# A change to a kernel

A Trainium2 kernel in raw Bass. Each change is traced through the code before it is run; then its result is given, and at the end why.

## The inputs

From the reference program:

~~~python
kernel_name = 'mk_conv_preact_d2_conv_nchw256_r4_c5e8cd'
~~~

The reference program's inputs, by name, type and shape:

~~~text
x: float32 [32, 64, 28, 28]
L0_conv_w1: float32 [256, 64, 3, 3]
L0_conv_bn1_scale: float32 [256]
L0_conv_bn1_bias: float32 [256]
L0_conv_bn1_mean: float32 [256]
L0_conv_bn1_var: float32 [256]
L0_conv_w2: float32 [256, 64, 3, 3]
L0_conv_bn2_scale: float32 [256]
L0_conv_bn2_bias: float32 [256]
L0_conv_bn2_mean: float32 [256]
L0_conv_bn2_var: float32 [256]
L0_conv_lambdas: float32 [4]
L1_conv_masks: float32 [8, 128, 128]
L1_conv_conv_w: float32 [1, 3, 7, 7]
L1_conv_in_gamma: float32 [64]
L1_conv_in_beta: float32 [64]
~~~

## The kernel

This version passes the check below. Parts that the changes do not touch are left out, as marked.

~~~python
from contextlib import ExitStack
import numpy as np
import concourse.bass as bass
from concourse import mybir
ALU = mybir.AluOpType
ACT = mybir.ActivationFunctionType
AX_X = mybir.AxisListType.X
F32 = mybir.dt.float32
BF16 = mybir.dt.bfloat16
F16 = mybir.dt.float16
P = 128
B, C, H, W = 32, 64, 28, 28
# ... lines 13 to 18 stand in the diff
PAD = (H + 2) * PW
KS = 9
CH = 4
CP = CH * W
NJ = H // CH
MB, MH, MW = 8, 128, 128
KW = 7
NCH = 3
EPS = 1e-5
ROUND = 1.5 * 2.0 ** 23
IMG = 2046.0
GATE = 1024.0
BASE = 1324.0
MID = 144.0 / GATE
REACH = 600.0
# ... lines 34 to 42 stand in the diff
K_RW = K_SEL + 64
K_N = K_RW + CH * CP
Q_SCALE, Q_BIAS, Q_MEAN, Q_VAR, Q_LAM, Q_GAMMA, Q_BETA, Q_N = 0, 4, 8, 12, 16, 18, 19, 20
CLEARED = 5
BIG = 1024
LOW = 512 - HALF
AT_GROUP = 496
AT_ATT = 392
def wait(eng, sem, count):
    if count > 0:
        eng.wait_ge(sem, count)
def has(t):
    return 0 <= t < NT
def build(nc, x, w1, w2, par, scale1, masks, band_w, cst, out):
# ... lines 57 to 62 left out
    with ctx:
        def sb(name, shape, dt):
            return ctx.enter_context(nc.sbuf_tensor(name, shape, dt))
        def sem(name):
            return ctx.enter_context(nc.semaphore(name))
        X = sb("X", [P, NT, HW], F32)
        o = sb("o", [P, NT, HW], F32)
        signs = sb("signs", [P, HW], F16)
        E = sb("E", [P, 2, PAD], F16)
        round1 = sb("round1", [P, HW], F32)
        first = sb("first", [P, 2, HW], F16)
        round2 = sb("round2", [P, 2, HW], F16)
        gate0 = sb("gate0", [P, 2, HW], F16)
        S2 = sb("S2", [P, 2, 2, PAD], F16)
# ... lines 77 to 103 left out
        w2t = sb("w2t", [P, 9, 2 * 64], F16)
        wa = sb("wa", [P, 2, 2, 3, 64], BF16)
        join_w = sb("join_w", [P, P], F16)
        half_w = sb("half_w", [P, P], F16)
        cs = sb("cs", [P, K_N], F32)
        band = sb("band", [CP, NCH * 3 * CH, W], F32)
        prm = sb("prm", [P, Q_N], F32)
# ... lines 111 to 113 left out
        shf = sb("shf", [P, 4], F32)
# ... lines 115 to 118 left out
        thr = sb("thr", [P, 2], F32)
        flip_row = sb("flip_row", [P, P], F16)
        flip_col = sb("flip_col", [P, 2], F32)
# ... lines 122 to 125 left out
        kap = sb("kap", [P, 2], F32)
        kaps = sb("kaps", [P, 1], F32)
        beta = sb("beta", [P, 1], F32)
# ... lines 129 to 131 left out
        warm = sb("warm", [P, HALF], F16)
        idle = sb("idle", [P, 4], F32)
        mh = sb("mh", [MW, MB, H], F32)
        mhw = sb("mhw", [CP, MB + 2, NJ], F32)
        mlo = sb("mlo", [CP, MB, NJ], F32)
        mT = sb("mT", [CP, B, NJ], F32)
        mR = sb("mR", [CP, 2, CP], F32)
        def late(t, n, rows=P):
            return o[0:rows, :, :].rearrange("p t n -> p (t n)")[:, t * HW:t * HW + n]
# ... lines 141 to 147 stand in the diff
        big = [ctx.enter_context(nc.psum_tensor(f"big{i}", [P, BIG], F32)) for i in range(3)]
        small = [ctx.enter_context(nc.psum_tensor(f"small{i}", [P, 512], F32)) for i in range(2)]
        SLOT = {"c2_0": 0, "c1_1": 0, "c1_0": 1, "y": 1, "c2_1": 2, "join": 2}
# ... lines 151 to 166 stand in the diff
            sem(n) for n in ("w2_signs", "w2_sums", "w2_flips", "w2_ready", "col_read"))
        cleared, prep, prep_pow, bn1_ready = sem("cleared"), sem("prep"), sem("prep_pow"), sem("bn1_ready")
        parts_ready, mix_ready, beta_ready, beta_sum = (
            sem(n) for n in ("parts_ready", "mix_ready", "beta_ready", "beta_sum"))
        mask_h, mask_hs, mask_hw, mask_mix, mask_turned, mask_rows = (
            sem(n) for n in ("mask_h", "mask_hs", "mask_hw", "mask_mix", "mask_turned", "mask_rows"))
        mask_stored, half_ready, mix_prep = sem("mask_stored"), sem("half_ready"), sem("mix_prep")
        stats = [sem(f"stats{i}") for i in range(3)]
        local = [sem(f"local{i}") for i in range(3)]
        group1, group2 = sem("group1"), sem("group2")
        mean1, mean2 = sem("mean1"), sem("mean2")
        steps1, steps2 = sem("steps1"), sem("steps2")
        var1, var2 = sem("var1"), sem("var2")
        rstd1, rstd2, shift2 = sem("rstd1"), sem("rstd2"), sem("shift2")
        bias1, shift1, square1 = sem("bias1"), sem("shift1"), sem("square1")
        signed, joined, packed = sem("signed"), sem("joined"), sem("packed")
        conv1_done, rounded1, whole1, parted1 = sem("conv1_done"), sem("rounded1"), sem("whole1"), sem("parted1")
        gated0, gated = sem("gated0"), sem("gated")
        conv2_done, rounded2, whole2, split = sem("conv2_done"), sem("rounded2"), sem("whole2"), sem("split")
# ... lines 186 to 207 left out
        def _(sp):
# ... lines 209 to 218 left out
            def store_attention(t):
                if has(t) and t % 2:
                    sp.wait_ge(sigm, t // 2 + 1)
                    sp.dma_start(a_group[t // 2], att_s[:, :]).then_inc(att_stored, 16)
            def load_attention(t):
                if not has(t):
                    return
                sp.wait_ge(att_stored, (t // 2 + 1) * 16)
                wait(sp, o_ready, t - 1)
                for i in range(2):
                    sp.dma_start(att_b[64 * i:64 * i + 64, t % 2, :],
                                 a_dram[t * 2 + i].partition_broadcast(64)).then_inc(att_bc[t % 2], 16)
            def store_out(t):
                if not has(t):
                    return
                if t < POOL_SUMS:
                    sp.wait_ge(fin_added, t + 1)
                else:
# ... lines 237 to 246 stand in the diff
            load_x(3)
            sp.dma_start(band[:, :, :], band_w).then_inc(band_in, 16)
            for t in range(4, NT):
                load_x(t)
            for g in range(2):
                sp.wait_ge(mask_rows, g + 1)
                sp.dma_start(m_dram.rearrange("(g b) (j n) -> g (b j) n", g=2, n=CP)[g], mR[:, g, :])\
                  .then_inc(mask_stored, 16)
            sp.wait_ge(mask_stored, 32)
# ... lines 256 to 268 left out
            sp.wait_ge(stored, NT * 16)
        @block.gpsimd
        def _(pool):
            def clear_borders():
                flat = S2[:, :, :, :].rearrange("p a q n -> p (a q) n")
                inside = flat[:, :, 2 * PW - 1:2 * PW + 1]
                sides = bass.AP(inside.tensor, inside.offset, [list(inside.ap[0]), list(inside.ap[1]),
                                                               [PW, H - 1], [1, 2]])
                pool.memset(flat[:, :, 0:PW + 1], 0.0).then_inc(cleared, 1)
# ... lines 278 to 296 stand in the diff
                then(pool.tensor_tensor(rest[:, 0, :], alpha_s[:, :], part[:, 0, :], ALU.subtract))
# ... lines 298 to 303 stand in the diff
                    for r in range(2):
                        for n in range(3):
                            pool.tensor_scalar(wa[:, i, r, n, :], cs[:, K_SEL:K_SEL + 64], part[:, n, r:r + 1],
                                               -2.0 * GATE if i else 2.0, ALU.mult, ALU.mult).then_inc(mix_ready, 1)
            def power1(n):
                a, z = BATCHES[n]
                pool.wait_ge(var1, n + 1)
                pool.tensor_tensor(r1[:, a:z], ve1[:, a:z], mhalf[:, 0:z - a], ALU.pow).then_inc(rstd1, 1)
            def make_bias1(n):
                a, z = BATCHES[n]
                pool.wait_ge(beta_ready, 1)
                pool.wait_ge(rstd1, n + 1)
                pool.tensor_tensor(nmr1[:, a:z], nm1[:, a:z], r1[:, a:z], ALU.mult).then_inc(shift1, 1)
                pool.wait_ge(shift1, n + 1)
                pool.tensor_scalar(b1[:, a:z], nmr1[:, a:z], beta[:, :], None, ALU.add).then_inc(bias1, 1)
# ... lines 319 to 345 left out
            def scale3(t):
# ... lines 347 to 354 left out
                pool.tensor_tensor(nsc3[:, one], r3[:, one], ng5[:, :], ALU.mult).then_inc(nscale3, 1)
                pool.wait_ge(nscale3, t + 1)
                pool.tensor_scalar(bi3[:, one], mv[:, 2, t, 0:1], nsc3[:, one], g5[:, 1:2], ALU.mult, ALU.add)\
                    .then_inc(scale3_ready, 1)
                pool.tensor_scalar(sc3[:, one], nsc3[:, one], -1.0, None, ALU.mult).then_inc(scale3_ready, 1)
            def last_sum(t):
                if has(t):
                    pool.wait_ge(fin_relu, t + 1)
                    pool.tensor_tensor(o[:, t, :], o[:, t, :], X[:, t, :], ALU.add).then_inc(fin_added, 1)
            pool.memset(mhalf[:, :], -0.5).then_inc(half_ready, 1)
            pool.memset(E[:, :, :], 0.0).then_inc(cleared, 1)
            pool.wait_ge(half_ready, 1)
            pool.wait_ge(prep, 1)
# ... lines 368 to 381 stand in the diff
                last_sum(k - 7)
                scale3(k - 6)
                if k in BATCH_STEP:
                    power1(BATCH_STEP[k])
                    make_bias1(BATCH_STEP[k])
                power2(k - 1)
# ... lines 388 to 405 left out
        def _(act):
            def sign_x(t):
                if not has(t):
                    return
                act.wait_ge(mean1, batch(t) + 1)
                wait(act, joined, t)
                act.activation(signs[:, :], X[:, t, :], ACT.Sign, bias=nm1[:, t:t + 1]).then_inc(signed, 1)
            def pack_signs(t):
                if not has(t):
                    return
                if t == 0:
# ... lines 417 to 432 stand in the diff
                    return
                act.wait_ge(conv2_done, t * 2 + hh + 1)
                wait(act, whole2, t * 2 + hh - 1)
                wait(act, split, t * 2 + hh - 1)
                act.activation(round2[:, hh, :], sums(f"c2_{hh}"), ACT.Copy, bias=BASE - MID).then_inc(rounded2, 1)
            def move_back(t, hh):
                if not has(t):
                    return
                act.wait_ge(rounded2, t * 2 + hh + 1)
                wait(act, y_done, (t - 2) * 2 + hh + 1)
                act.activation(RD[:, t % 2, hh, 0, :], round2[:, hh, :], ACT.Copy, bias=-BASE).then_inc(whole2, 1)
# ... lines 444 to 449 left out
            def normalise2(t):
                if has(t):
                    act.wait_ge(shift2, t + 1)
                    act.activation(o[:, t, :], X[:, t, :], ACT.Identity, bias=nmr2[:, t:t + 1],
                                   scale=r2[:, t:t + 1]).then_inc(norm2, 1)
            def sigmoid(t):
                if has(t) and t % 2:
                    act.wait_ge(att_done, t // 2 + 1)
                    wait(act, att_stored, t // 2 * 16)
                    act.activation(att_s[:, :], small[0][0:4 * NJ, AT_ATT:AT_ATT + CP], ACT.Sigmoid).then_inc(sigm, 1)
            def repeat_picks():
                act.wait_ge(cst_rest, 16)
                act.activation(picks[:, :, :], cs[0:4 * NJ, K_ID:K_ID + 4 * NJ].unsqueeze(2)
                               .to_broadcast([4 * NJ, 4 * NJ, 64]), ACT.Copy).then_inc(picks_ready, 1)
            def last_relu(t):
                if has(t):
                    act.wait_ge(scale3_ready, 2 * t + 2)
                    act.activation(o[:, t, :], o[:, t, :], ACT.Relu, bias=bi3[:, t:t + 1],
                                   scale=sc3[:, t:t + 1]).then_inc(fin_relu, 1)
            def sign_w1(q):
                act.wait_ge(w1_in[q], 16)
# ... lines 471 to 491 stand in the diff
                move_back(k, 0)
                if has(k + 1):
                    round_sums1(k + 1, 0)
                sigmoid(k - 3)
                round_sums2(k, 1)
                move_back(k, 1)
                if has(k + 1):
                    round_sums1(k + 1, 1)
                sign_x(k + 2)
# ... lines 501 to 515 left out
        def _(dve):
# ... lines 517 to 521 left out
            def stats_x(t):
                if has(t):
                    dve.wait_ge(x_in[t], 16)
                    stats_of(t, 0, X[:, t, :])
# ... lines 526 to 536 left out
            def group_terms(n, a, z, nm, ve, mean, chain, count, var):
                ps = group_at(n, z - a).rearrange("p (t m) -> p m t", m=2)
                dve.tensor_scalar(nm[:, a:z], ps[:, 0, :], -1.0, None, ALU.mult).then_inc(mean, 1)
                dve.tensor_scalar(veps[:, n, a:z], ps[:, 1, :], EPS, None, ALU.add).then_inc(chain, 1)
                dve.tensor_tensor(dm[:, n, a:z], mv[:, n, a:z, 0], ps[:, 0, :], ALU.subtract).then_inc(chain, 1)
                dve.wait_ge(chain, 2 * count)
                if z - a == 1:
                    dve.scalar_tensor_tensor(ve[:, a:z], dm[:, n, a:z], dm[:, n, a:z], veps[:, n, a:z],
                                             ALU.mult, ALU.add).then_inc(var, 1)
                    return
                dve.tensor_tensor(dm2[:, a:z], dm[:, n, a:z], dm[:, n, a:z], ALU.mult).then_inc(square1, 1)
                dve.wait_ge(square1, count - 2)
                dve.tensor_tensor(ve[:, a:z], dm2[:, a:z], veps[:, n, a:z], ALU.add).then_inc(var, 1)
            def terms1(n):
                dve.wait_ge(group1, n + 1)
                group_terms(0, *BATCHES[n], nm1, ve1, mean1, steps1, n + 1, var1)
            def terms2(t):
                if has(t):
# ... lines 555 to 571 stand in the diff
                    wait(dve, y_done, (t - 2) * 2 + hh + 1)
                    dve.scalar_tensor_tensor(RD[:, t % 2, hh, 1, :], round2[:, hh, :], BASE, sums(f"c2_{hh}"),
                                             ALU.subtract, ALU.subtract).then_inc(split, 1)
            def finish_block(t):
                if has(t):
                    dve.wait_ge(y_done, 2 * t + 2)
                    dve.wait_ge(rstd1, batch(t) + 1)
                    wait(dve, x1_ready, t - 1)
                    dve.scalar_tensor_tensor(acc0[:, t % 2, :], X[:, t, :], r1[:, t:t + 1], sums("y"),
                                             ALU.mult, ALU.add).then_inc(y_added, 1)
            def add_x(t):
                dve.wait_ge(block_relu, t + 1)
                dve.wait_ge(x1_ready, t)
                dve.tensor_tensor(X[:, t, :], X[:, t, :], acc0[:, t % 2, :], ALU.add).then_inc(x1_ready, 1)
# ... lines 586 to 590 left out
            def reduce_chunks(t, n):
# ... lines 592 to 596 left out
                ps = small[1 - n % 2][0:CP, 0:nj * (P + 2)].rearrange("p (j m) -> p j m", m=P + 2)
                dst = [red[:, t // 2 % 2, c, 1 + j0:1 + j0 + nj, 2 * (t % 2):2 * (t % 2) + 2] for c in range(2)]
# ... lines 599 to 601 left out
            def attend_last(t):
                dve.wait_ge(att_spread, t - POOL_ATTENDS + 1)
                dve.tensor_tensor(o[:, t, :], o[:, t, :], big[t % 2][:, LOW:LOW + HW], ALU.mult).then_inc(o_last, 1)
            def last_sum(t):
                dve.wait_ge(fin_relu, t + 1)
                dve.tensor_tensor(o[:, t, :], o[:, t, :], X[:, t, :], ALU.add).then_inc(fin_last, 1)
            n_prep = [0]
            def link(ins):
                n_prep[0] += 1
                ins.then_inc(prep, 1)
                dve.wait_ge(prep, n_prep[0])
            def scales():
                dve.wait_ge(prep_pow, 1)
                link(dve.tensor_tensor(inv[:, :], prm[:, Q_SCALE:Q_SCALE + 4], rs[:, :], ALU.mult))
# ... lines 616 to 628 stand in the diff
                link(dve.tensor_scalar(at_near[:, :], at_near[:, :], 0.0, None, ALU.is_gt))
                link(dve.scalar_tensor_tensor(thr[:, :], near[:, :], 0.5, at_near[:, :], ALU.add, ALU.subtract))
            def sign_weights(q):
                dve.wait_ge(scale_sign, 1)
                dve.wait_ge(w1_signs, q + 1)
# ... lines 634 to 682 stand in the diff
            dve.memset(half_w[64:P, 64:P], 1.0).then_inc(half_ones, 1)
            dve.wait_ge(par_in, 16)
            dve.tensor_scalar(pv[:, :], prm[:, Q_VAR:Q_VAR + 4], EPS, None, ALU.add).then_inc(prep, 1)
            n_prep[0] += 1
            stats_x(0)
            scales()
# ... lines 689 to 728 stand in the diff
                    stats_x(t)
            stats_o(10)
            add_x(15)
            stats_x1(15)
            reduce_chunks(14, 0)
            terms2(15)
# ... lines 735 to 748 left out
        def _(pe):
            def group_1(n):
                a, z = BATCHES[n]
                pe.wait_ge(local[0], z)
                wait(pe, var1, n)
                if n >= 3:
                    wait(pe, pooled, 3 * (a - 4))
                pe.matmul(group_at(0, z - a), cs[:, K_PAIR:K_PAIR + P],
                          mv[:, 0, a:z, :].rearrange("p t m -> p (t m)"), start=True, stop=True).then_inc(group1, 1)
            def group_2(t):
                if not has(t):
                    return
                pe.wait_ge(local[1], t + 1)
                wait(pe, pooled, 3 * t - 4)
                wait(pe, sigm, (t - 1) // 2)
                pe.matmul(group_at(1), cs[:, K_PAIR:K_PAIR + P], mv[:, 1, t, :], start=True, stop=True)\
                  .then_inc(group2, 1)
            def join(t):
# ... lines 767 to 775 stand in the diff
                at = (row0 + dy) * PW + dx
                return bass.AP(src.tensor, src.offset + at, [list(src.ap[0]), [PW, RH], [1, W]])
            def conv1(t, q):
# ... lines 779 to 787 stand in the diff
                                       w1t[64 * hh:64 * hh + 64, q, s, :],
                                       window(RH * hh, s // 3, s % 3, E[64 * hh:64 * hh + 64, t % 2, :]),
# ... lines 790 to 800 stand in the diff
                                           w2t[64 * r:64 * r + 64, s, 64 * q:64 * q + 64],
                                           window(RH * hh, s // 3, s % 3, S2[64 * r:64 * r + 64, t % 2, q, :]),
                                           start=(s == 0), stop=(s == 8))
                mm.then_inc(conv2_done, 1)
            def mix(t, hh):
                if not has(t):
                    return
                pe.wait_ge(split, 2 * t + hh + 1)
                if has(t + 1):
                    pe.wait_ge(gated, 2 * t + 3)
                pe.wait_ge(whole2, 2 * t + hh + 1)
                if t == 0 and hh == 0:
                    pe.wait_ge(mix_ready, 12)
                at = LOW + HALF * hh
                for m in range(6):
                    r, n = m // 3, m % 3
                    for i in range(2):
                        mm = pe.matmul(big[SLOT["y"]][64 * i:64 * i + 64, at:at + HALF], wa[:, i, r, n, :],
# ... lines 819 to 821 left out
            def turn(t, n):
# ... lines 823 to 833 left out
                for j in range(3 * n, min(3 * n + 3, NJ)):
                    at = (j - 3 * n) * (P + 2)
                    mm = pe.matmul(small[1 - n % 2][0:CP, at:at + P + 2], o[:, t, CP * j:CP * (j + 1)],
                                   cs[:, K_ID:K_ID + P + 2], start=True, stop=True)
                mm.then_inc(turned, 1)
            def attention(t):
# ... lines 840 to 845 left out
                for m in range(9):
                    c, dj = m // 3, m % 3
                    mm = pe.matmul(small[0][0:4 * NJ, AT_ATT:AT_ATT + CP],
# ... lines 849 to 852 left out
            def keep_clock(n, bank):
                for _ in range(n):
                    pe.matmul(bank[:, LOW:512], warm[:, 0:P], warm[:, :], start=True, stop=True)
            def spread_attention(t):
# ... lines 857 to 860 left out
                for at in range(0, HW, CP):
                    row = at // CP * 4 + 2 * (t % 2)
                    for a, b in ((at, min(at + CP, HALF)), (max(at, HALF), at + CP)):
                        if a < b:
                            mm = pe.matmul(big[t % 2][:, LOW + a:LOW + b],
                                           picks[:, row:row + 2, :].rearrange("p r c -> p (r c)"),
                                           att_s[:, a - at:b - at], start=True, stop=True)
# ... lines 868 to 874 stand in the diff
                mm.then_inc(mask_h, 1)
            def resize_mask_w():
                pe.wait_ge(mask_hs, 1)
                pe.wait_ge(cst_rest, 16)
                pe.wait_ge(var1, 3)
                for k in range(CH):
                    mm = pe.matmul(small[1][0:CP, 0:MB * NJ], cs[:, K_RW + CP * k:K_RW + CP * (k + 1)],
# ... lines 882 to 888 stand in the diff
                                   mT[:, 16 * g:16 * g + 16, :].rearrange("p b j -> p (b j)"),
                                   cs[0:CP, K_ID:K_ID + CP], start=True, stop=True)
                mm.then_inc(mask_turned, 1)
# ... lines 892 to 902 stand in the diff
                                       start=(s == 0), stop=(s == 8))
                mm.then_inc(w2_sums, 1)
# ... lines 905 to 933 stand in the diff
                    group_1(BATCH_STEP[k])
# ... lines 935 to 956 stand in the diff
            attention(13)
            for n in range(3):
                turn(14, n)
            pe.wait_ge(split, 2 * NT)
            keep_clock(8, big[2])
            group_2(15)
            keep_clock(10, big[2])
            for n in range(3):
                turn(15, n)
            keep_clock(3, big[2])
            attention(15)
            keep_clock(2, big[2])
            for t in range(POOL_ATTENDS, NT):
                spread_attention(t)
def resize_weights(n_in, n_out):
# ... lines 972 to 974 left out
    at = (np.arange(n_out, dtype=f) + f(0.5)) * inv - f(0.5)
    w = np.maximum(f(0), f(1) - np.abs(at[None, :] - np.arange(n_in, dtype=f)[:, None]) / kernel)
    return (w / w.sum(axis=0, keepdims=True)).astype(f)
def constants():
    cst = np.zeros((P, K_N), np.float32)
# ... lines 980 to 991 left out
def kernel(x, L0_conv_w1, L0_conv_bn1_scale, L0_conv_bn1_bias, L0_conv_bn1_mean, L0_conv_bn1_var, L0_conv_w2,
# ... lines 993 to 998 left out
    w2 = np.asarray(L0_conv_w2).reshape(2, 2, 64, C, 9)
    w2_l = np.ascontiguousarray(w2.transpose(1, 3, 4, 0, 2)).reshape(P, 2 * 9 * 64)
    prm = np.zeros((P, Q_N), np.float32)
    for at, one, two in ((Q_SCALE, L0_conv_bn1_scale, L0_conv_bn2_scale), (Q_BIAS, L0_conv_bn1_bias, L0_conv_bn2_bias),
                         (Q_MEAN, L0_conv_bn1_mean, L0_conv_bn2_mean), (Q_VAR, L0_conv_bn1_var, L0_conv_bn2_var)):
# ... lines 1004 to 1006 left out
    prm[:, Q_GAMMA] = np.tile(np.asarray(L1_conv_in_gamma), 2)
    prm[:, Q_BETA] = np.tile(np.asarray(L1_conv_in_beta), 2)
# ... lines 1009 to 1031 left out
~~~

## The check

Each version is built for the chip and then run in the instruction-level simulator with its race detector on. The run must end, and the outputs must be finite and agree with the reference within bounds. A version can fail by a data race, a semaphore race, a deadlock, NaN or inf, wrong values, a read of memory that it has not written, or a refusal by the build. The simulator fills memory that was never written with NaN and refuses most reads of bytes that still belong to an earlier tile.

## Change 1, to the kernel above

~~~diff
--- before.py
+++ after.py
@@ -13,6 +13,7 @@
 HW = H * W
 HALF = HW // 2
 RH = H // 2
+TOP = RH + 1
 NT = B // 2
 G = 4
 PW = W + 2
@@ -34,9 +35,9 @@
 SELECTED = 5.0
 K_PAIR = 0
 K_JOIN = K_PAIR + P
-K_RH = K_JOIN + P
-K_FIRST = K_RH + H
-K_ID = K_FIRST
+K_FIRST = K_JOIN + P
+K_RH = K_FIRST
+K_ID = K_RH + H
 K_MEAN = K_ID + P
 K_FOLD = K_MEAN + 2
 K_SEL = K_FOLD + P
@@ -141,7 +142,9 @@
         w1f = late(4, 2 * KS * P).rearrange("p (q n) -> p q n", q=2)
         w2f = late(7, 2 * 9 * 64)
         mfull = late(9, MB * MW, MH).rearrange("p (b w) -> p b w", w=MW)
-        scale_f = late(15, 2 * P)
+        scale_row = sb("scale_row", [1, 2 * P], F32)
+        row_s = sb("row_s", [1, 2 * P], F16)
+        ones_row = sb("ones_row", [1, P], F16)
         w1s = sb("w1s", [P, 2, KS, P], F16)
         scale_s = sb("scale_s", [P, 2 * P], F16)
         w2s = sb("w2s", [P, 9, 2 * 64], F16)
@@ -151,16 +154,20 @@
         def sums(name, first_half=0, halves=2):
             at = LOW + HALF * first_half
             return big[SLOT[name]][:, at:at + halves * HALF]
-        def inside(padded):
-            at = padded[:, PW + 1:PW + 1 + (H - 1) * PW + W]
-            return bass.AP(at.tensor, at.offset, [list(at.ap[0]), [PW, H], [1, W]])
+        def c1(t, q):
+            return "c2_1" if t == 0 and q == 1 else f"c1_{q}"
+        def inside(padded, row=0, rows=H):
+            at = padded[:, PW + 1 + row * PW:PW + 1 + (row + rows - 1) * PW + W]
+            return bass.AP(at.tensor, at.offset, [list(at.ap[0]), [PW, rows], [1, W]])
         def group_at(n, t=1):
             return small[1 - n][:, AT_GROUP:AT_GROUP + 2 * t]
         x_in = [sem(f"x_in{t}") for t in range(NT)]
         w1_in = [sem(f"w1_in{q}") for q in range(2)]
         w2_in, par_in, cst_in, mask_in, band_in = (
             sem(n) for n in ("w2_in", "par_in", "cst_in", "mask_in", "band_in"))
-        cst_rest, scale_in, half_ones = sem("cst_rest"), sem("scale_in"), sem("half_ones")
+        cst_rest, row_in, half_ones = sem("cst_rest"), sem("row_in"), sem("half_ones")
+        row_signed, row_spread, ones_ready = sem("row_signed"), sem("row_spread"), sem("ones_ready")
+        top1, parted_top, gated_top = sem("top1"), sem("parted_top"), sem("gated_top")
         w1_signs, w1_ready, join_ready = sem("w1_signs"), sem("w1_ready"), sem("join_ready")
         scale_sign = sem("scale_sign")
         w2_signs, w2_sums, w2_flips, w2_ready, col_read = (
@@ -237,10 +244,11 @@
                     sp.wait_ge(fin_last, t - POOL_SUMS + 1)
                 sp.dma_start(out_v[t], o[:, t, :]).then_inc(stored, 16)
             load_x(0)
+            sp.dma_start(cs[:, 0:K_FIRST], cst[:, 0:K_FIRST]).then_inc(cst_in, 16)
             for q in range(2):
                 sp.dma_start(w1f[:, q, :], w1[:, q, :]).then_inc(w1_in[q], 16)
+            sp.dma_start(w2f, w2).then_inc(w2_in, 16)
             load_x(1)
-            sp.dma_start(w2f, w2).then_inc(w2_in, 16)
             sp.dma_start(cs[:, K_FIRST:K_N], cst[:, K_FIRST:K_N]).then_inc(cst_rest, 16)
             sp.dma_start(mfull, masks.rearrange("b h w -> h b w")).then_inc(mask_in, 16)
             load_x(2)
@@ -278,19 +286,27 @@
                 pool.memset(flat[:, :, PAD - PW - 1:PAD], 0.0).then_inc(cleared, 1)
                 pool.memset(sides, 0.0).then_inc(cleared, 1)
                 pool.memset(red[:, :, :, :, :], 0.0).then_inc(cleared, 1)
-            def mix_scales():
-                steps = [0]
-                def then(ins):
-                    steps[0] += 1
-                    ins.then_inc(mix_prep, 1)
-                    pool.wait_ge(mix_prep, steps[0])
+            n_mix = [0]
+            def then(ins):
+                n_mix[0] += 1
+                ins.then_inc(mix_prep, 1)
+                pool.wait_ge(mix_prep, n_mix[0])
+            def fold_scales():
                 pool.wait_ge(par_in, 16)
                 pool.wait_ge(bn1_ready, 1)
+                then(pool.tensor_tensor(kap[:, :], shf[:, 2:4], prm[:, Q_LAM:Q_LAM + 2], ALU.mult))
+                pool.tensor_tensor(kaps[:, :], kap[:, 0:1], kap[:, 1:2], ALU.add).then_inc(beta_sum, 1)
                 then(pool.tensor_tensor(alpha[:, :], inv[:, 2:4], prm[:, Q_LAM:Q_LAM + 2], ALU.mult))
                 then(pool.tensor_scalar(ng5[:, :], prm[:, Q_GAMMA:Q_GAMMA + 1], -SELECTED, None, ALU.mult))
                 then(pool.tensor_scalar(g5[:, :], prm[:, Q_GAMMA:Q_GAMMA + 2], SELECTED, None, ALU.mult))
-                then(pool.tensor_tensor(kap[:, :], shf[:, 2:4], prm[:, Q_LAM:Q_LAM + 2], ALU.mult))
-                pool.tensor_tensor(kaps[:, :], kap[:, 0:1], kap[:, 1:2], ALU.add).then_inc(beta_sum, 1)
+            def flip_weights():
+                pool.wait_ge(w2_signs, 1)
+                pool.wait_ge(w2_flips, 2)
+                for a, z in ((0, 5), (5, 9)):
+                    pool.tensor_tensor(w2t[:, a:z, :], w2s[:, a:z, :],
+                                       flip_row[:, :].unsqueeze(1).to_broadcast([P, z - a, P]), ALU.mult)\
+                        .then_inc(w2_ready, 1)
+            def mix_parts():
                 pool.wait_ge(col_read, 1)
                 then(pool.tensor_tensor(alpha_s[:, :], alpha[:, :], flip_col[:, :], ALU.mult))
                 then(pool.tensor_copy(part[:, 0, :], alpha_s[:, :]))
@@ -298,6 +314,22 @@
                 then(pool.tensor_copy(part[:, 1, :], rest[:, 0, :]))
                 then(pool.tensor_tensor(rest[:, 1, :], rest[:, 0, :], part[:, 1, :], ALU.subtract))
                 then(pool.tensor_copy(part[:, 2, :], rest[:, 1, :]))
+            def mix_masks():
+                pool.wait_ge(mask_hs, 4)
+                n_r = B // MB
+                m_v = mT[:, :, :].rearrange("p (b r) j -> p b r j", r=n_r)
+                for r in range(n_r):
+                    at = (r + 0.5) / n_r - 0.5
+                    lo = 0 if at < 0 else 1
+                    hi_w = at + 1 if at < 0 else at
+                    pool.tensor_scalar(mlo[:, :, :], mhw[:, lo:lo + MB, :], 1.0 - hi_w, None, ALU.mult)\
+                        .then_inc(mask_mix, 1)
+                    pool.wait_ge(mask_mix, 3 * r + 1)
+                    pool.tensor_scalar(m_v[:, :, r, :], mhw[:, lo + 1:lo + 1 + MB, :], hi_w, None, ALU.mult)\
+                        .then_inc(mask_mix, 1)
+                    pool.wait_ge(mask_mix, 3 * r + 2)
+                    pool.tensor_tensor(m_v[:, :, r, :], m_v[:, :, r, :], mlo[:, :, :], ALU.add).then_inc(mask_mix, 1)
+                    pool.wait_ge(mask_mix, 3 * r + 3)
             def mix_weights():
                 pool.wait_ge(cst_rest, 16)
                 for i in range(2):
@@ -368,14 +400,17 @@
             pool.tensor_tensor(rs[:, :], pv[:, :], mhalf[:, 0:4], ALU.pow).then_inc(prep_pow, 1)
             power1(0)
             clear_borders()
+            fold_scales()
+            flip_weights()
             power1(1)
-            mix_scales()
+            mix_parts()
             mix_weights()
+            make_bias1(0)
+            mix_masks()
+            make_bias1(1)
             power1(2)
-            for n in range(3):
-                make_bias1(n)
+            make_bias1(2)
             pool.wait_ge(cleared, CLEARED)
-            pool.wait_ge(mask_mix, 8)
             for k in range(1, NT):
                 attend(k - 5)
                 add_x(k - 1)
@@ -417,16 +452,28 @@
                     act.wait_ge(cleared, 1)
                 act.wait_ge(joined, t + 1)
                 wait(act, conv1_done, t * 2 - 2)
+                if t == 1:
+                    for hh in range(2):
+                        p = act.activation(inside(E[:, t % 2, :], RH * hh, RH),
+                                           small[hh][:, 0:HALF].rearrange("p (h w) -> p h w", w=W), ACT.Copy)
+                    p.then_inc(packed, 1)
+                    return
                 act.activation(inside(E[:, t % 2, :]), sums("join").rearrange("p (h w) -> p h w", w=W), ACT.Copy)\
                    .then_inc(packed, 1)
             def round_sums1(t, q):
                 act.wait_ge(conv1_done, t * 2 + q + 1)
                 wait(act, whole1, t * 2 + q)
-                act.activation(round1[:, :], sums(f"c1_{q}"), ACT.Copy, bias=ROUND, scale=1.0 / IMG)\
+                act.activation(round1[:, :], sums(c1(t, q)), ACT.Copy, bias=ROUND, scale=1.0 / IMG)\
                    .then_inc(rounded1, 1)
                 act.wait_ge(rounded1, t * 2 + q + 1)
                 wait(act, parted1, t * 2 + q - 1)
                 wait(act, gated0, t * 2 + q - 1)
+                if t == 0:
+                    act.activation(first[:, q, 0:TOP * W], round1[:, 0:TOP * W], ACT.Copy, bias=-ROUND)\
+                       .then_inc(top1, 1)
+                    act.activation(first[:, q, TOP * W:HW], round1[:, TOP * W:HW], ACT.Copy, bias=-ROUND)\
+                       .then_inc(whole1, 1)
+                    return
                 act.activation(first[:, q, :], round1[:, :], ACT.Copy, bias=-ROUND).then_inc(whole1, 1)
             def round_sums2(t, hh):
                 if not has(t):
@@ -471,21 +518,22 @@
                 act.activation(w1s[:, q, :, :].rearrange("p s o -> p (s o)"), w1f[:, q, :], ACT.Sign)\
                    .then_inc(w1_signs, 1)
             act.dma_start(prm[:, :], par).then_inc(par_in, 16)
-            act.dma_start(cs[:, 0:K_FIRST], cst[:, 0:K_FIRST]).then_inc(cst_in, 16)
-            act.dma_start(scale_f, scale1.partition_broadcast(P)).then_inc(scale_in, 16)
+            act.dma_start(scale_row[:, :], scale1.unsqueeze(0)).then_inc(row_in, 16)
             act.wait_ge(half_ready, 1)
             act.activation(idle[:, :], mhalf[:, 0:4], ACT.Sign)
-            act.wait_ge(scale_in, 16)
-            act.activation(scale_s[:, :], scale_f, ACT.Sign).then_inc(scale_sign, 1)
+            act.wait_ge(row_in, 16)
+            act.activation(row_s[:, :], scale_row[:, :], ACT.Sign).then_inc(row_signed, 1)
+            act.wait_ge(row_spread, 1)
+            act.activation(scale_s[:, :], small[0][:, 0:2 * P], ACT.Copy).then_inc(scale_sign, 1)
             sign_x(0)
             sign_w1(0)
             pack_signs(0)
             sign_w1(1)
-            sign_x(1)
             act.wait_ge(w2_in, 16)
             act.activation(w2s[:, :, :].rearrange("p s o -> p (s o)"), w2f, ACT.Sign).then_inc(w2_signs, 1)
             for q in range(2):
                 round_sums1(0, q)
+            sign_x(1)
             pack_signs(1)
             for k in range(NT):
                 round_sums2(k, 0)
@@ -555,17 +603,29 @@
                     dve.wait_ge(group2, t + 1)
                     group_terms(1, t, t + 1, nm2, ve2, mean2, steps2, t + 1, var2)
             def gates(t, q):
+                row = TOP if t == 0 else 0
+                at = row * W
                 dve.wait_ge(whole1, t * 2 + q + 1)
-                dve.tensor_scalar(gate0[:, q, :], first[:, q, :], thr[:, q:q + 1], GATE, ALU.is_gt, ALU.mult)\
+                dve.tensor_scalar(gate0[:, q, at:HW], first[:, q, at:HW], thr[:, q:q + 1], GATE, ALU.is_gt, ALU.mult)\
                    .then_inc(gated0, 1)
-                dve.scalar_tensor_tensor(sums(f"c1_{q}"), first[:, q, :], -IMG, sums(f"c1_{q}"), ALU.mult, ALU.add)\
-                   .then_inc(parted1, 1)
+                ps = sums(c1(t, q))[:, at:HW]
+                dve.scalar_tensor_tensor(ps, first[:, q, at:HW], -IMG, ps, ALU.mult, ALU.add).then_inc(parted1, 1)
                 dve.wait_ge(parted1, t * 2 + q + 1)
                 wait(dve, conv2_done, t * 2 - 2)
-                dve.scalar_tensor_tensor(inside(S2[:, t % 2, q, :]),
-                                         sums(f"c1_{q}").rearrange("p (h w) -> p h w", w=W), thr[:, q:q + 1],
-                                         gate0[:, q, :].rearrange("p (h w) -> p h w", w=W), ALU.is_gt, ALU.add)\
+                dve.scalar_tensor_tensor(inside(S2[:, t % 2, q, :], row, H - row),
+                                         ps.rearrange("p (h w) -> p h w", w=W), thr[:, q:q + 1],
+                                         gate0[:, q, at:HW].rearrange("p (h w) -> p h w", w=W), ALU.is_gt, ALU.add)\
                    .then_inc(gated, 1)
+            def gates_top(q):
+                n = TOP * W
+                dve.wait_ge(top1, q + 1)
+                dve.tensor_scalar(gate0[:, q, 0:n], first[:, q, 0:n], thr[:, q:q + 1], GATE, ALU.is_gt, ALU.mult)
+                ps = sums(c1(0, q))[:, 0:n]
+                dve.scalar_tensor_tensor(ps, first[:, q, 0:n], -IMG, ps, ALU.mult, ALU.add).then_inc(parted_top, 1)
+                dve.wait_ge(parted_top, q + 1)
+                dve.scalar_tensor_tensor(inside(S2[:, 0, q, :], 0, TOP), ps.rearrange("p (h w) -> p h w", w=W),
+                                         thr[:, q:q + 1], gate0[:, q, 0:n].rearrange("p (h w) -> p h w", w=W),
+                                         ALU.is_gt, ALU.add).then_inc(gated_top, 1)
             def split_sums(t, hh):
                 if has(t):
                     dve.wait_ge(rounded2, t * 2 + hh + 1)
@@ -616,13 +676,14 @@
                 link(dve.tensor_tensor(mshift[:, :], prm[:, Q_MEAN:Q_MEAN + 4], inv[:, :], ALU.mult))
                 dve.tensor_tensor(shf[:, :], prm[:, Q_BIAS:Q_BIAS + 4], mshift[:, :], ALU.subtract)\
                    .then_inc(bn1_ready, 1)
-            def thresholds():
+            def nearest():
                 dve.wait_ge(bn1_ready, 1)
                 link(dve.scalar_tensor_tensor(near[:, :], inv[:, 0:2], -1.0, inv[:, 0:2], ALU.mult, ALU.max))
                 link(dve.tensor_scalar(ainv[:, :], near[:, :], 1e-30, None, ALU.max))
                 link(dve.reciprocal(near[:, :], ainv[:, :]))
                 link(dve.scalar_tensor_tensor(at_near[:, :], shf[:, 0:2], -1.0, near[:, :], ALU.mult, ALU.mult))
                 link(dve.tensor_scalar(near[:, :], at_near[:, :], REACH, -REACH, ALU.min, ALU.max))
+            def thresholds():
                 link(dve.tensor_scalar(near[:, :], near[:, :], ROUND, ROUND, ALU.add, ALU.subtract))
                 link(dve.tensor_tensor(at_near[:, :], near[:, :], ainv[:, :], ALU.mult))
                 link(dve.tensor_tensor(at_near[:, :], at_near[:, :], shf[:, 0:2], ALU.add))
@@ -634,49 +695,35 @@
                 dve.tensor_tensor(w1t[:, q, :, :], w1s[:, q, :, :],
                                   scale_s[:, q * P:(q + 1) * P].unsqueeze(1).to_broadcast([P, KS, P]), ALU.mult)\
                    .then_inc(w1_ready, 1)
-            def flip_weights():
+            def flip_rows():
                 dve.wait_ge(w2_sums, 1)
                 dve.tensor_scalar(flip_row[:, :], small[0][:, 0:P], 0.0, 0.5, ALU.is_ge, ALU.subtract)\
                    .then_inc(w2_flips, 1)
                 dve.wait_ge(w2_flips, 1)
-                dve.scalar_tensor_tensor(w2t[:, :, :], w2s[:, :, :], 2.0 / GATE,
-                                         flip_row[:, :].unsqueeze(1).to_broadcast([P, 9, P]),
-                                         ALU.mult, ALU.mult).then_inc(w2_ready, 1)
+                dve.tensor_scalar(flip_row[:, :], flip_row[:, :], 2.0 / GATE, None, ALU.mult).then_inc(w2_flips, 1)
             def flip_columns():
                 dve.wait_ge(w2_sums, 2)
-                dve.tensor_scalar(flip_col[:, :], small[1][:, 0:2], 0.0, 0.5, ALU.is_ge, ALU.subtract)\
+                dve.tensor_scalar(flip_col[:, :], big[0][:, 0:2], 0.0, 0.5, ALU.is_ge, ALU.subtract)\
                    .then_inc(col_read, 1)
             def keep_beta():
                 dve.wait_ge(beta_sum, 2)
-                dve.tensor_copy(beta[:, :], small[1][:, 0:1]).then_inc(beta_ready, 1)
+                dve.tensor_copy(beta[:, :], big[0][:, 8:9]).then_inc(beta_ready, 1)
             def keep_mask_h():
                 dve.wait_ge(mask_h, 1)
                 dve.tensor_copy(mh[:, :, :].rearrange("p b h -> p (b h)"), small[0][:, 0:MB * H])\
                    .then_inc(mask_hs, 1)
-            def mask_work():
+            def keep_mask_hw():
                 dve.wait_ge(mask_hw, 1)
                 ps = small[1][0:CP, 0:MB * NJ].rearrange("p (b j) -> p b j", j=NJ)
                 dve.tensor_copy(mhw[:, 1:MB + 1, :], ps).then_inc(mask_hs, 1)
                 dve.tensor_copy(mhw[:, 0, :], ps[:, 0, :]).then_inc(mask_hs, 1)
                 dve.tensor_copy(mhw[:, MB + 1, :], ps[:, MB - 1, :]).then_inc(mask_hs, 1)
-                dve.wait_ge(mask_hs, 4)
-                n_r = B // MB
-                m_v = mT[:, :, :].rearrange("p (b r) j -> p b r j", r=n_r)
-                for r in range(n_r):
-                    at = (r + 0.5) / n_r - 0.5
-                    lo = 0 if at < 0 else 1
-                    hi_w = at + 1 if at < 0 else at
-                    dve.tensor_scalar(mlo[:, :, :], mhw[:, lo:lo + MB, :], 1.0 - hi_w, None, ALU.mult)\
-                       .then_inc(mask_mix, 1)
-                    dve.wait_ge(mask_mix, 2 * r + 1)
-                    dve.scalar_tensor_tensor(m_v[:, :, r, :], mhw[:, lo + 1:lo + 1 + MB, :], hi_w, mlo[:, :, :],
-                                             ALU.mult, ALU.add).then_inc(mask_mix, 1)
-                    dve.wait_ge(mask_mix, 2 * r + 2)
             def keep_mask_rows():
                 dve.wait_ge(mask_turned, 1)
                 for g in range(2):
                     dve.tensor_copy(mR[:, g, :], small[0][0:CP, CP * g:CP * (g + 1)]).then_inc(mask_rows, 1)
             dve.memset(warm[:, :], 0.0).then_inc(warm_ready, 1)
+            dve.memset(ones_row[:, :], 1.0).then_inc(ones_ready, 1)
             dve.memset(half_w[0:64, 64:P], 0.0).then_inc(half_ones, 1)
             dve.memset(half_w[64:P, 0:64], 0.0).then_inc(half_ones, 1)
             dve.memset(half_w[0:64, 0:64], 1.0).then_inc(half_ones, 1)
@@ -689,40 +736,44 @@
             terms1(0)
             dve.wait_ge(cst_in, 16)
             dve.tensor_copy(join_w[:, :], cs[:, K_JOIN:K_JOIN + P]).then_inc(join_ready, 1)
+            nearest()
             sign_weights(0)
+            thresholds()
+            sign_weights(1)
             stats_x(1)
-            sign_weights(1)
-            thresholds()
+            dve.wait_ge(cleared, CLEARED)
+            gates_top(0)
             terms1(1)
-            flip_weights()
+            flip_rows()
+            gates_top(1)
             flip_columns()
-            dve.wait_ge(cleared, CLEARED)
-            gates(0, 0)
-            keep_mask_h()
-            gates(0, 1)
+            keep_beta()
+            for q in range(2):
+                gates(0, q)
             stats_x(2)
-            stats_x(3)
             for k in range(NT):
                 stats_o(k - 6)
                 split_sums(k, 0)
                 if k == 0:
-                    terms1(2)
+                    stats_x(3)
                 if k in BATCH_STEP:
                     terms1(BATCH_STEP[k])
                 stats_x1(k - 1)
                 reduce_chunks(k - 2, 0)
                 if has(k + 1):
                     gates(k + 1, 0)
+                if k == 0:
+                    keep_mask_h()
                 split_sums(k, 1)
+                if k == 0:
+                    terms1(2)
+                    keep_mask_hw()
                 terms2(k - 1)
-                if k == 0:
-                    mask_work()
                 if has(k + 1):
                     gates(k + 1, 1)
+                finish_block(k)
                 if k == 0:
-                    keep_beta()
                     keep_mask_rows()
-                finish_block(k)
                 reduce_chunks(k - 2, 1)
                 reduce_chunks(k - 2, 2)
                 for t in X_STATS.get(k, ()):
@@ -767,9 +818,14 @@
                 if not has(t):
                     return
                 pe.wait_ge(signed, t + 1)
-                wait(pe, split if t > 1 else packed, 2 * t - 2 if t > 1 else t)
+                if t == 1:
+                    pe.wait_ge(w2_flips, 1)
+                    pe.wait_ge(var1, 2)
+                else:
+                    wait(pe, split, 2 * t - 2)
                 for hh in range(2):
-                    mm = pe.matmul(sums("join", hh, 1), join_w[:, :], signs[:, HALF * hh:HALF * (hh + 1)],
+                    dst = small[hh][:, 0:HALF] if t == 1 else sums("join", hh, 1)
+                    mm = pe.matmul(dst, join_w[:, :], signs[:, HALF * hh:HALF * (hh + 1)],
                                    start=True, stop=True)
                 mm.then_inc(joined, 1)
             def window(row0, dy, dx, src):
@@ -779,9 +835,10 @@
                 pe.wait_ge(packed, t + 1)
                 if q == 0:
                     wait(pe, y_added, t - 1)
+                    wait(pe, gated, 2 * t - 1)
                 else:
                     wait(pe, split, 2 * t - 1)
-                acc = big[SLOT[f"c1_{q}"]]
+                acc = big[SLOT[c1(t, q)]]
                 for s in range(KS):
                     for hh in range(2):
                         mm = pe.matmul(acc[:, LOW + HALF * hh:LOW + HALF * (hh + 1)],
@@ -790,11 +847,18 @@
                                        start=(s == 0), stop=(s == KS - 1))
                 mm.then_inc(conv1_done, 1)
             def conv2(t, hh):
-                pe.wait_ge(gated, 2 * t + 2)
+                if t == 0 and hh == 0:
+                    pe.wait_ge(gated_top, 2)
+                    pe.wait_ge(beta_ready, 1)
+                    pe.wait_ge(w2_ready, 1)
+                else:
+                    pe.wait_ge(gated, 2 * t + 2)
                 if hh == 1 and has(t + 1):
                     pe.wait_ge(packed, t + 2)
                 acc = big[SLOT[f"c2_{hh}"]]
                 for s in range(9):
+                    if t == 0 and hh == 0 and s == 5:
+                        pe.wait_ge(w2_ready, 2)
                     for r in range(2):
                         for q in range(2):
                             mm = pe.matmul(acc[64 * q:64 * q + 64, LOW + HALF * r:LOW + HALF * (r + 1)],
@@ -868,7 +932,7 @@
                 mm.then_inc(att_spread, 1)
             def resize_mask():
                 pe.wait_ge(mask_in, 16)
-                pe.wait_ge(w2_flips, 1)
+                pe.wait_ge(packed, 2)
                 for b in range(MB):
                     mm = pe.matmul(small[0][:, b * H:(b + 1) * H], mfull[:, b, :], cs[:, K_RH:K_RH + H],
                                    start=True, stop=True)
@@ -882,7 +946,7 @@
                                    mh[:, :, k:H:CH], start=(k == 0), stop=(k == CH - 1))
                 mm.then_inc(mask_hw, 1)
             def turn_mask():
-                pe.wait_ge(mask_mix, 8)
+                pe.wait_ge(mask_mix, 12)
                 pe.wait_ge(mask_hs, 1)
                 for g in range(2):
                     mm = pe.matmul(small[0][0:CP, CP * g:CP * (g + 1)],
@@ -892,11 +956,9 @@
             def sum_weights(across):
                 pe.wait_ge(w2_signs, 1)
                 pe.wait_ge(half_ones, 4)
-                if across:
-                    pe.wait_ge(var1, 2)
                 for s in range(9):
                     if across:
-                        mm = pe.matmul(small[1][:, 0:2], w2s[:, s, :], half_w[:, 0:P:64],
+                        mm = pe.matmul(big[0][:, 0:2], w2s[:, s, :], half_w[:, 0:P:64],
                                        start=(s == 0), stop=(s == 8))
                     else:
                         mm = pe.matmul(small[0][:, 0:P], half_w[:, :], w2s[:, s, :],
@@ -905,29 +967,32 @@
             def fold_beta():
                 pe.wait_ge(beta_sum, 1)
                 pe.wait_ge(cst_rest, 16)
-                pe.wait_ge(mask_hs, 4)
-                pe.matmul(small[1][:, 0:1], cs[:, K_FOLD:K_FOLD + P], kaps[:, :],
+                pe.matmul(big[0][:, 8:9], cs[:, K_FOLD:K_FOLD + P], kaps[:, :],
                           start=True, stop=True).then_inc(beta_sum, 1)
+            def spread_row():
+                pe.wait_ge(ones_ready, 1)
+                pe.wait_ge(row_signed, 1)
+                pe.matmul(small[0][:, 0:2 * P], ones_row[:, :], row_s[:, :], start=True, stop=True)\
+                  .then_inc(row_spread, 1)
             pe.wait_ge(warm_ready, 1)
-            keep_clock(14, big[0])
+            keep_clock(10, big[0])
+            spread_row()
+            keep_clock(3, big[0])
             pe.wait_ge(cst_in, 16)
             group_1(0)
-            keep_clock(4, big[0])
+            keep_clock(3, big[0])
             pe.wait_ge(join_ready, 1)
             join(0)
             keep_clock(6, big[0])
             pe.wait_ge(w1_ready, 1)
             conv1(0, 0)
-            group_1(1)
             pe.wait_ge(w1_ready, 2)
             conv1(0, 1)
+            group_1(1)
             sum_weights(False)
             sum_weights(True)
+            fold_beta()
             join(1)
-            resize_mask()
-            pe.wait_ge(col_read, 1)
-            keep_clock(8, small[1])
-            pe.wait_ge(w2_ready, 1)
             for k in range(NT):
                 conv2(k, 0)
                 if k in BATCH_STEP:
@@ -935,22 +1000,22 @@
                 if has(k + 1):
                     conv1(k + 1, 0)
                 if k == 0:
+                    resize_mask()
                     group_1(2)
                 attention(k - 3)
                 turn(k - 2, 0)
                 conv2(k, 1)
-                if k == 0:
-                    resize_mask_w()
                 if k == 1:
                     pe.wait_ge(mask_rows, 2)
                 group_2(k - 1)
                 if has(k + 1):
                     conv1(k + 1, 1)
                 if k == 0:
-                    fold_beta()
-                    turn_mask()
+                    resize_mask_w()
                 for hh in range(2):
                     mix(k, hh)
+                if k == 0:
+                    turn_mask()
                 turn(k - 2, 1)
                 turn(k - 2, 2)
                 join(k + 2)
~~~

### Trace

1. Hunks in order.
 - TOP = 15; K_FIRST moves ahead of K_RH.
 - `scale_row`, `row_s`, `ones_row` replace `scale_f`.
 - `c1(t,q)` puts c1 of t=0, q=1 in slot 2; `inside` takes rows.
 - New semaphores: row_in, row_signed, row_spread, ones_ready, top1, parted_top, gated_top.
 - SP loads are reordered.
 - Pool: `fold_scales`, `flip_weights`, `mix_parts`, `mix_masks` (mask_mix to 12), new call order.
 - ACT: `pack_signs(1)` reads small[0] and small[1]; `round_sums1` at t=0 splits into top1 and whole1; the scale comes through small[0].
 - DVE: partial `gates`, `gates_top`, `nearest`, `flip_rows`; `flip_columns` reads big[0][:,0:2]; `keep_beta` reads big[0][:,8:9]; new order.
 - PE: `join(1)` into small; `conv1`/`conv2` waits; `resize_mask` waits packed 2; `sum_weights(True)` and `fold_beta` go to big[0]; `spread_row`; new order.

2. Is K_RH loaded before `resize_mask` reads it? It now lies in `cs[:, K_FIRST:K_N]`, signalled by cst_rest, and `resize_mask` waits only mask_in and packed. Earlier on the same PE queue, `fold_beta` has `pe.wait_ge(cst_rest, 16)`, so the bytes have landed.

3. Scale row: the DMA fills [1,256], ACT signs it into row_s, and PE waits ones_ready and row_signed, writing 256 fp32 columns of small[0] with K=1. ACT copies after row_spread. The next writer of small[0], `sum_weights(False)`, waits w2_signs, which ACT raises after that copy. Ordered.

4. Does conv2(0,0) see all its S2 rows? For hh=0 the window covers padded rows 0 to 15, so image rows 0 to 14, which are TOP=15 rows, signalled by gated_top 2. `gates(0,q)` writes image rows 15 to 27, padded rows 16 onward, disjoint from that read. Borders: E gives one count and clear_borders four, and DVE waits CLEARED=5 before `gates_top(0)`. conv2(0,1) waits gated 2.

5. Is gate0's top ready for the third instruction of `gates_top`? The first one carries no increment; the second carries parted_top, which is waited. VectorE's queue is strict FIFO, and the later instruction's completion is the one waited on. ACT's whole read of PSUM precedes top1 through rounded1. first's two halves are disjoint. No fault follows.

6. Slots at t=0: LOW=120, so data runs over columns 120 to 904 of a two-bank tensor. conv1(0,1) goes to big[2], where join(0) was read; conv1(0,0) already waited packed 1. conv2(0,1) overwrites big[2] after gated 2. conv1(1,0) uses big[1] after `wait(pe, gated, 2 * t - 1)` = 1, the end of gates(0,0). conv1(1,1) uses big[0] after split 1. Closed.

7. small banks. join(1) writes small[0] and small[1]: `w2_flips` 1 closes the flip_rows read of small[0], and `var1` 2 closes terms1(1)'s read at column 496 of small[1]. `resize_mask` waits packed 2, after ACT has read both. group_1(2) stands behind that on PE. `resize_mask_w` waits mask_hs 1 and var1 3; `turn_mask` waits mask_hs 1, and its mask_mix 12 matches four trips of three.

8. Deadlock? DVE's gates_top(0) needs top1, hence conv1(0,0), hence w1_ready, hence scale_sign, all earlier. terms1(1) needs group_1(1), after conv1(0,1); stats_x(1) precedes. flip_rows needs w2_sums 1. Pool sits in flip_weights until w2_flips 2, having already run fold_scales, so beta_sum 1 exists. keep_beta needs beta_sum 2 from fold_beta, which needs only beta_sum 1 and cst_rest. At k=0, terms1(2) follows split_sums(0,1); PE reaches resize_mask_w after conv2(0,1). mix needs mix_ready, raised by Pool before mix_masks. keep_mask_rows now follows finish_block, matching turn_mask after mix. No cycle in the printed lines.

9. Flip arithmetic: sign times ±0.5 times 2/GATE, the former product split in two. Pool waits w2_flips 2 and touches SBUF only. Values agree.

10. Now big[0]'s first bank. `sum_weights(True)` writes columns 0:2; DVE reads them with `dve.tensor_scalar(flip_col[:, :], big[0][:, 0:2], ...).then_inc(col_read, 1)` after w2_sums 2. PE's next instruction is `pe.matmul(big[0][:, 8:9], ...)`. Both lie in the same 2 KiB bank and on all four quadrants. What makes this matmul wait for the DVE read? Its waits are `pe.wait_ge(beta_sum, 1)` and `pe.wait_ge(cst_rest, 16)`. beta_sum 1 comes from Pool in fold_scales, before Pool's own `wait_ge(col_read, 1)` in mix_parts. cst_rest is a DMA. Neither depends on flip_columns.

11. Does something on the DVE side order it the other way? flip_columns waits w2_sums 2 only; the wait on beta_sum 2 comes afterwards, in keep_beta. So from w2_sums 2 on, PE may write column 8 while DVE reads columns 0:2. The removed lines matter: fold_beta formerly had `wait_ge(mask_hs, 4)`, and PE had `wait_ge(col_read, 1)` before its further use of small[1].

12. Do disjoint columns excuse it? The Trainium skill's PSUM page says a TensorE write and a VectorE read in one bank and quadrant collide even at disjoint columns, and that guarding is by bank × quadrant. The kernel guards this way elsewhere: group_1 at column 496 waits pooled for reads at columns 0 to 389. By likely timing DVE is still in gates_top(1) when fold_beta runs, so actual overlap is possible rather than sure; the order is missing on every schedule.

13. The later write is safe: conv2(0,0) waits beta_ready, which follows both DVE reads of big[0].

14. Weighing: rows, slots, counts and loads close. The one open access is fold_beta against flip_columns in bank 0 of big[0], an unordered PE write and DVE read. The forecast is a PSUM bank race; the main doubt is whether the detector demands order or only catches overlap in time.

Verdict before the run: it fails with a data race (chance of passing: 30 in 100).

### Result

The version failed with a data race.

~~~text
PsumBankConflict: PSUM bank conflict (core 0): DVE READ(big0) and the earlier PE WRITE(big0) both use PSUM bank 0, partitions 0-31, and nothing orders them: the earlier instruction is PE instruction #82 and engine DVE is only synchronized with PE instructions through #81.
Prior Instruction I-2490 :  PE Matmult wait:S[cst_rest]>=16 out=[dt.float32@big0_set+8:[[1024, 128], [1, 1]]] in=[dt.float32@kaps_set:[[1, 128], [1, 1]], dt.float32@cs_set+414:[[1054, 128], [1, 128]]] start_tensor_calc=True stop_tensor_calc=True tile_size=(128, 128) tile_position=(0, 0)  update:S[beta_sum]++1
Current Instruction I-1487 : DVE TensorScalarPtr wait:S[w2_sums]>=2 out=[dt.float32@flip_col_set:[[2, 128], [1, 2]]] in=[dt.float32@big0_set:[[1024, 128], [1, 2]], 0, 0.5] op0=AluOpType.is_ge reverse0=False op1=AluOpType.subtract reverse1=False apply_transpose=False is_tensor_scalar_addr=False is_scalar_tensor_tensor=False is_tensor_tensor_scan=False negate_second_output=False  update:S[col_read]++1
~~~

## Trying a fix

Steps 10 to 12 found this fault. The PE Matmult at `big0_set+8`, instruction #82, is `fold_beta`; the DVE read of `big0` is `flip_columns`, synchronized only through #81. The repair tried here makes `fold_beta` wait for `col_read` 1, which completion of that read raises.

~~~diff
--- before.py
+++ after.py
@@ -966,4 +966,5 @@
                 mm.then_inc(w2_sums, 1)
             def fold_beta():
+                pe.wait_ge(col_read, 1)
                 pe.wait_ge(beta_sum, 1)
                 pe.wait_ge(cst_rest, 16)
~~~

The matmul into column 8 now starts only after the DVE read of columns 0:2, so the bank has an order. `flip_columns` needs `w2_sums` 2 and, before it, `gates_top(1)` and `terms1(1)`; PE has issued the work behind all of these before `fold_beta`, so no cycle appears. `col_read` keeps its single increment. The remaining risk is a second fault in the reordered parts that this one hid. Chance of passing: 83 in 100.

The patched version passed the check.

The pass confirms that a wait for `col_read` 1 in `fold_beta` gives the two accesses an order and adds no deadlock in the simulator; the patched version was not run on a chip. This cures the fault. It gives up the overlap of `fold_beta` with the DVE work up to `flip_columns`, and that of `join(1)` behind it with `gates_top(1)` and `flip_columns`; `join(1)` waits for `w2_flips` 1 in any case. The wait is not the only possible repair: column 8 could instead move to the second bank of `big[0]`, with its read in `keep_beta`; no run tested that.

## Why change 1 failed

The rule is the PSUM page's of the Trainium skill: guard by bank and quadrant, not by address. Before the change PE passed `pe.wait_ge(col_read, 1)` long before `fold_beta`, so the two small results in one bank were safe. The page says that a real overlap raises `PSUM_COLLISION` and can give the reader wrong data, so a run on a chip can end so when the two overlap in time. That overlap was not run.

The trace in hindsight. The forecast was right. Steps 10 and 11 decided it, and they hold: the two waits of `fold_beta` were followed to Pool and a DMA, and `flip_columns` was found to wait `w2_sums` alone. The run also settles the doubt of step 14: the checker asks for an order. Step 12's timing, that DVE is still in `gates_top(1)`, was a guess; the message fits it, because the PE write came first. The steps that found no fault, deadlock and row ranges among them, fit the pass of the patched version, which differs by one wait.

To carry over. When a change moves small results of different steps into one PSUM bank and drops the waits between them, check each matmul write against every other engine's pending read or write in the same bank and quadrant, even at disjoint columns.
